# A change to a kernel

A Trainium2 kernel in raw Bass. Each change is traced through the code before it is run; then its result is given, and at the end why.

## The inputs

From the reference program:

~~~python
kernel_name = 'mk_decoder_preln_d2_seqx_r8_7fca3c'
~~~

The reference program's inputs, by name, type and shape:

~~~text
x: float32 [4, 256, 128]
ctx_1024: float32 [4, 256, 128]
mask_BxS2_ik0: int32 [4, 256]
L0_attn_wq: float32 [128, 128]
L0_attn_wk: float32 [128, 128]
L0_attn_wv: float32 [128, 128]
L0_xattn_Wq: float32 [128, 128]
L0_xattn_Wk: float32 [128, 128]
L0_xattn_Wv: float32 [128, 128]
L0_xattn_Wo: float32 [128, 128]
L0_xattn_W_bias: float32 [256, 256]
L0_ffn_w_gate: float32 [8, 128]
L0_ffn_w_in: float32 [8, 512, 128]
L0_ffn_w_out: float32 [8, 128, 512]
L1_attn_Wq: float32 [128, 128]
L1_attn_bq: float32 [128]
L1_attn_Wk: float32 [128, 128]
L1_attn_bk: float32 [128]
L1_attn_Wv: float32 [128, 128]
L1_attn_bv: float32 [128]
L1_attn_Wo: float32 [128, 128]
L1_attn_bo: float32 [128]
L1_xattn_WQ: float32 [128, 128]
L1_xattn_WK: float32 [128, 128]
L1_xattn_WV: float32 [128, 128]
L1_xattn_WO: float32 [128, 128]
L1_ffn_Wg: float32 [4, 128, 4]
L1_ffn_bg: float32 [4, 4]
L1_ffn_W1: float32 [4, 128, 512]
L1_ffn_b1: float32 [4, 512]
L1_ffn_W2: float32 [4, 512, 128]
L1_ffn_b2: float32 [4, 128]
~~~

## The kernel

This version passes the check below. Parts that the changes do not touch are left out, as marked.

~~~python
import concourse.bass as bass
from concourse import mybir
from contextlib import ExitStack
B, T, D = 4, 256, 128
H, DH = 16, 8
P = 128
NT = B * T // P
TPB = T // P
HALF = B * T // 2
HPG = 4
G = H // HPG
QUAD = P // HPG
MAXROW = 3 * DH
E0, F0 = 8, 512
E1, F1, R1 = 4, 512, 4
FC = F1 // P
LN_EPS, Z_EPS = 1e-5, 1e-6
class OwnOrder:
    def __init__(self, engine, semaphore):
        self.engine, self.semaphore, self.base, self.n = engine, semaphore, 0, 0
    def mark(self, instruction):
        instruction.then_inc(self.semaphore, 1)
        self.n += 1
    def wait(self):
        self.engine.wait_ge(self.semaphore, self.base + self.n)
    def step(self, instruction):
        self.mark(instruction)
        self.wait()
# ... lines 29 to 34 left out
def decoder_kernel(nc, w, out):
# ... lines 36 to 39 left out
    with ctx:
        def sb(name, shape, dt=f32):
            return ctx.enter_context(nc.sbuf_tensor(name, shape, dt))
        def sem(name):
            return ctx.enter_context(nc.semaphore(name))
        x = sb("x", [P, NT, D])
        ident = sb("ident", [P, P])
        identb = sb("identb", [P, P], bf16)
# ... lines 48 to 53 stand in the diff
        tie1 = sb("tie1", [P, E1, E1])
        wgate0 = sb("wgate0", [P, E0])
        wi0 = sb("wi0", [P, E0, F0 // P, D])
        wo0 = sb("wo0", [P, E0, F0 // P, D])
        wqkv1 = sb("wqkv1", [P, 3, D])
        bqkv1 = sb("bqkv1", [P, 3, D])
        wo1 = sb("wo1", [P, D])
# ... lines 61 to 70 left out
        v1_tok = sb("v1_tok", [P, NT, D])
# ... lines 72 to 99 left out
        xnT = sb("xnT", [P, B * T])
        big = sb("big", [P, 8192])
        bigr = sb("bigr", [P, 8192], f32r)
        ps = ctx.enter_context(nc.psum_tensor("ps", [P, 8, 512], f32))
# ... lines 104 to 108 left out
        rot2 = tuple(big[:, n:n + 1024].rearrange("p (a n) -> p a n", a=2) for n in (1024, 7168))
        ctx_max = big[:, 6144:6912].rearrange("p (m k d) -> p m k d", m=3, k=TPB)
# ... lines 111 to 114 left out
        km = bigr[:, 4096:8192].rearrange("p (h t) -> p h t", h=H)
        vaug = sb("vaug", [P, TPB, H, QUAD])
        nmax = sb("nmax", [P, TPB, G, P])
        prob = big[:, 0:4096].rearrange("p (s n) -> p s n", s=8)
        oT = big[:, 6144:7168].rearrange("p (g t) -> p g t", g=G)
        gt, eqt = (xn[:, n:n + 4, :].rearrange("p n d -> p (n d)") for n in (0, 4))
        we0 = big[:, 7168:8192].rearrange("p (e d) -> p e d", e=E0)
        ratio = big[:, 4096:5120]
        gate_q = big[:, 0:1024]
# ... lines 124 to 139 stand in the diff
        ghi = bigr[:, 0:4096].rearrange("p (u c n) -> p u c n", u=2, c=FC)
        glo = bigr[:, 4096:8192].rearrange("p (u c n) -> p u c n", u=2, c=FC)
        xhi, xlo = k1hi, k1lo
        oN = sb("oN", [P, TPB, D])
        odif = sb("odif", [P, TPB, D])
        vmean = sb("vmean", [P, B, D])
        mxq = sb("mxq", [P, 2, 2 * TPB, 32])
# ... lines 147 to 159 left out
        S = {}
        def s(name):
            if name not in S:
                S[name] = sem(name)
            return S[name]
        LAYERS = ("at0", "xa0", "ff0", "at1", "xa1", "ff1")
        def ln(L, each):
            return each * LAYERS.index(L)
        block = ctx.enter_context(nc.Block())
        def wait(engine, semaphore, value):
            if not isinstance(value, int) or value > 0:
                engine.wait_ge(semaphore, value)
# ... lines 172 to 176 left out
        def pipelined(engine, step, before_first=None, before_loop=None, beside={}):
# ... lines 178 to 197 left out
        def _(sp):
            def load(name, dst, src):
                sp.dma_start(dst, src).then_inc(s("ld_" + name), 16)
            load("x", x[:, :, :], w["x"].rearrange("(n p) d -> p n d", p=P))
            load("w0", w0[:, :, :], w["w0"])
            load("rope", rope[:, :, :], w["rope"])
            load("sel", sel, w["sel"])
            load("sel", one_row[:, :], w["one_row"])
            load("xa0", wx0[:, :, :], w["wx0"])
            load("xa0", wbiasT[:, :, :], w["wbiasT"])
            load("gate0", wgate0[:, :], w["wgate0"])
            load("gate0", tie0[:, :, :], w["tie0"].partition_broadcast(P))
            load("at1", wqkv1[:, :, :], w["wqkv1"])
            load("at1", bqkv1[:, :, :], w["bqkv1"].partition_broadcast(P))
            load("at1", wo1[:, :], w["wo1"])
            load("at1", bo1[:, :], w["bo1"].partition_broadcast(P))
# ... lines 214 to 219 stand in the diff
            load("xa1", mask_i[:, :], w["mask"])
            load("ff1", wg1[:, :, :], w["wg1"])
            load("ff1", bg1[:, :, :], w["bg1"].partition_broadcast(P))
            load("ff1", b1[:, :, :], w["b1"])
            load("ff1", b2[:, :], w["b2"])
            load("ff1", tie1[:, :, :], w["tie1"].partition_broadcast(P))
            load("ff1", sel_e[:, :, :], w["sel_e"])
            load("ff0", wi0[:, :, :, :], w["wi0"])
            load("ff0", wo0[:, :, :, :], w["wo0"])
            def attention_keys(L):
                def keys(b, g):
# ... lines 231 to 233 left out
                    sp.wait_ge(s(L + "_s"), H * b + HPG * g + HPG)
                    for j in range(HPG):
                        rows = slice(QUAD * j, QUAD * j + QUAD)
# ... lines 237 to 247 left out
            attention_keys("xa1")
            rows = out.rearrange("(n p) d -> p n d", p=P)
            for hf in range(2):
                n = slice(4 * hf, 4 * hf + 4)
                sp.wait_ge(s("final"), hf + 1)
                sp.dma_start(rows[:, n, :], x[:, n, :]).then_inc(s("stored"), 16)
            sp.wait_ge(s("stored"), 32)
        @block.gpsimd
        def _(pool):
            own = OwnOrder(pool, s("pool_own"))
            pool.sem_inc(s("ff1_pad"), 2)
            pool.memset(halfs[:, :], -0.5).then_inc(s("const"), 1)
            pool.memset(mean_w[:, :], 1.0 / T).then_inc(s("const"), 1)
            pool.memset(nmax[:, :, :, :], 0.0).then_inc(s("const"), 1)
            pool.memset(vaug[:, :, :, :], 0.0).then_inc(s("const"), 1)
            pool.memset(km[:, :, :].bitcast(f32), 0.0).then_inc(s("const"), 1)
# ... lines 264 to 281 stand in the diff
                pool.wait_ge(s("at0_rot"), 4 + 2 * (n + 1))
                pool.tensor_tensor(rot1[1][:, a, :], rot1[1][:, a, :], rot2[1][:, a, :], ALU.add).then_inc(s("at0_sum1"), 1)
            pool.wait_ge(s("ctx_mx"), 1)
            for k in range(TPB):
                pool.tensor_tensor(ek[:, k, :, :], ek[:, k, :, :],
                                   ctx_max[:, 2, k:k + 1, :].broadcast_to([P, B, D]), ALU.subtract).then_inc(s("ctx_kd"), 1)
# ... lines 288 to 294 left out
            attention_values("at0", v_tok)
            pool.wait_ge(s("ctx_ek"), 1)
            pool.tensor_tensor(ekv[:, :, :, :], ek[:, :, :, :], ekv[:, :, :, :], ALU.mult).then_inc(s("ctx_ekv"), 1)
            def ratios(hf):
# ... lines 299 to 301 left out
                pool.tensor_tensor(ratio[:, c], ratio[:, c], weights[:, c], ALU.mult).then_inc(s("xa0_rat"), 1)
# ... lines 303 to 307 left out
            def weights_rest(e):
                pool.wait_ge(s("w1_hi"), e + 1)
                pool.tensor_tensor(w1lo[:, e, :], w1f[:, e, :], w1hi[:, e, :].bitcast(f32), ALU.subtract
                                   ).then_inc(s("w1_lo"), 1)
                pool.tensor_tensor(w2lo[:, e, :, :], w2f[:, e, :, :], w2hi[:, e, :, :].bitcast(f32), ALU.subtract
                                   ).then_inc(s("w1_lo"), 1)
            weights_rest(0)
            for n in range(NT):
                pool.wait_ge(s("ff0_pa"), n + 1)
                pool.wait_ge(s("ff0_pd"), n + 1)
                pool.tensor_tensor(prod[:, n % 2, 0:4, :], prod[:, n % 2, 0:4, :], prod[:, n % 2, 4:8, :], ALU.add
# ... lines 319 to 352 stand in the diff
            def round_(r):
                for u in range(2 * E1):
                    U, hf = 2 * E1 * r + u, u // E1
                    c = slice(hf * HALF, hf * HALF + HALF)
                    pool.wait_ge(s("ff1_cmb"), 2 + U + 1)
                    pool.wait_ge(s("ff1_pad"), 2 + U)
                    pool.tensor_tensor(cur[:, c], cur[:, c], yw[:, u % 2, :], ALU.add).then_inc(s("ff1_pad"), 1)
            with pool.Fori(0, R1) as r:
                round_(r)
        @block.scalar
        def _(act):
            for L in ("at0", "xa1"):
# ... lines 365 to 374 left out
            def evacuate_xnT(L, hf, bank=None):
                act.wait_ge(s("ln_xT"), ln(L, 2) + hf + 1)
                act.activation(xnT[:, hf * HALF:hf * HALF + HALF], ps[:, bank or 6 + hf, :], ACT.Copy
                               ).then_inc(s("ln_xnT"), 1)
            def context(tiles):
                for n in tiles:
# ... lines 381 to 384 left out
                    act.activation(v1_tok[:, n, :], ps[:, 4 + n % 2, 2 * D:3 * D], ACT.Copy).then_inc(s("ctx_ev"), 1)
            def stacked_keys(L, b, gg, bank=7):
                act.wait_ge(s(L + "_kstk"), 2 * b + gg + 1)
                for g in (2 * gg, 2 * gg + 1):
                    wait(act, s(L + "_km%d" % g), 16 * HPG * b)
                act.activation(ks[:, 2 * gg:2 * gg + 2, :], ps[:, bank, :].rearrange("p (g t) -> p g t", g=2),
                               ACT.Identity, bias=one_row[:, :]).then_inc(s(L + "_ksev"), 1)
# ... lines 392 to 402 left out
            for hf in range(2):
                act.wait_ge(s("at0_v"), hf + 1)
                act.activation(v_tok[:, 4 * hf:4 * hf + 4, :], ps[:, 6 + hf, :].rearrange("p (n d) -> p n d", d=D),
                               ACT.Copy).then_inc(s("at0_vev"), 1)
# ... lines 407 to 410 left out
            def before_at0_scores():
                rotated(1)
                act.wait_ge(s("ctx_kd"), TPB)
                act.activation(ek[:, :, :, :], ek[:, :, :, :], ACT.Exp).then_inc(s("ctx_ek"), 1)
                act.wait_ge(s("ctx_kd"), TPB + 1)
                act.activation(expbT[:, :, :], expbT[:, :, :], ACT.Exp).then_inc(s("ctx_ek"), 1)
            def evacuate_aft_sums(hf):
                c = slice(hf * HALF, hf * HALF + HALF)
                act.wait_ge(s("xa0_dn"), 2 * hf + 1)
                act.activation(weights[:, c], ps[:, 2 * hf, :], ACT.Copy).then_inc(s("xa0_dne"), 1)
                act.wait_ge(s("xa0_dn"), 2 * hf + 2)
                act.activation(ratio[:, c], ps[:, 2 * hf + 1, :], ACT.Copy, scale=0.5).then_inc(s("xa0_dne"), 1)
            def attention(L, causal):
# ... lines 424 to 427 left out
                def step(k, b, follow):
                    if follow is None and not causal and k == AFT_STEP + 1:
                        evacuate_aft_sums(0)
                    if 7 <= k < H + 7:
                        h = k - 7
                        if there(b):
                            act.wait_ge(s(L + "_s"), H + H * b + h + 1)
                            if h % HPG == 0:
                                act.wait_ge(s(L + "_pv"), G + G * b + h // HPG - 1)
                            c = slice(P if causal else 0, TPB * T)
                            act.activation(prob[:, h % 8, c], ps[:, 2 + h % 2, c], ACT.Exp, scale=DH ** -0.5
                                           ).then_inc(s(L + "_exp"), 1)
                    if k in (5, 7) and there(b):
                        stacked_queries(b, 2 + k // 7)
                    if k in (12, 15) and follow:
                        stacked_queries(b + 1, k // 15)
                    if k in (8, 15) and follow and there(b):
                        stacked_keys(L, b + 1, int(k == 15))
                    if k in (17, 25) and there(b):
                        gg = k // 8 - 2
                        act.wait_ge(s(L + "_pv"), G + G * b + 2 * gg + 2)
                        act.activation(oT[:, 2 * gg:2 * gg + 2, :], ps[:, 4, :].rearrange("p (g t) -> p g t", g=2),
                                       ACT.Copy).then_inc(s(L + "_oT"), 1)
                    if causal and k == 30 and there(b):
                        act.wait_ge(s(L + "_onT"), b + 1)
                        act.activation(oNT[:, :, :], ps[:, 7, 0:TPB * P].rearrange("p (t n) -> p t n", t=TPB),
                                       ACT.Copy).then_inc(s(L + "_onTev"), 1)
# ... lines 455 to 463 left out
            for k in range(2):
                act.wait_ge(s("we_pe"), 4 * (k + 1))
                act.activation(we0[:, 4 * k:4 * k + 4, :], ps[:, 4 + k, :].rearrange("p (e d) -> p e d", d=D),
                               ACT.Copy).then_inc(s("we_ev"), 1)
            for hf in range(2):
                evacuate_xnT("ff0", hf)
            for hf in range(2):
                act.wait_ge(s("ctx_k1"), hf + 1)
                act.activation(k1hi[:, hf * HALF:hf * HALF + HALF], ps[:, 6 + hf, :], ACT.Copy).then_inc(s("ctx_hi"), 1)
# ... lines 473 to 475 left out
            def rounded_weights(experts):
                for e in experts:
                    act.activation(w1hi[:, e, :], w1f[:, e, :], ACT.Copy)
                    act.activation(w2hi[:, e, :, :], w2f[:, e, :, :], ACT.Copy).then_inc(s("w1_hi"), 1)
            act.wait_ge(s("ld_w1"), 32)
            rounded_weights(range(1))
            act.wait_ge(s("ff0_dif"), 1)
            act.activation(dif[:, :], dif[:, :], ACT.Tanh).then_inc(s("ff0_th"), 1)
            act.wait_ge(s("ff0_cw"), 1)
            for n in range(NT):
                act.wait_ge(s("ff0_y"), n + 1)
                if n >= 2:
                    act.wait_ge(s("ff0_red"), n - 1)
                for e in range(E0 // 2):
                    last = act.activation(prod[:, n % 2, e, :], ps[:, 2 * (n % 2), e * D:e * D + D], ACT.Copy,
# ... lines 491 to 520 stand in the diff
                act.wait_ge(s("xa1_q"), hf + 1)
                act.activation(qhi[:, 0, hf * HALF:hf * HALF + HALF], ps[:, hf, :], ACT.Copy).then_inc(s("xa1_hi"), 1)
            attention("xa1", True)
            def spread_weights(U, u):
                act.wait_ge(s("ff1_bcd"), U + 1)
                act.activation(cwb[:, u % 8, :], ps[:, 6, :], ACT.Copy).then_inc(s("ff1_cwb"), 1)
            def gelus(U, u):
                for c in range(FC):
# ... lines 529 to 531 left out
                    act.activation(gel[:, c, :], ps[:, c, :], ACT.Gelu_apprx_tanh,
                                   bias=b1[:, u % E1, c:c + 1]).then_inc(s("ff1_gel"), 1)
# ... lines 534 to 536 left out
            def gate_rows(Hf, hf, bank=7):
                act.wait_ge(s("ff1_ct"), Hf + 1)
                act.activation(cwT[:, hf, :], ps[0:2 * E1, bank, :], ACT.Copy).then_inc(s("ff1_ctev"), 1)
# ... lines 540 to 562 left out
        def _(dve):
            own = OwnOrder(dve, s("dve_own"))
# ... lines 565 to 572 left out
            def ln_stats(L, hf):
                tiles = range(4 * hf, 4 * hf + 4)
                own.wait()
                for n in tiles:
                    own.mark(v.bn_stats(stats[:, n, :], x[:, n, :]))
                own.wait()
                for n in tiles:
                    v.bn_aggr(mv[:, n, :], stats[:, n, :]).then_inc(s("ln_mv"), 1)
            def ln_normalise(L, hf):
                dve.wait_ge(s("ln_rstd"), ln(L, 2) + hf + 1)
                for n in range(4 * hf, 4 * hf + 4):
                    v.tensor_scalar(xn[:, n, :], x[:, n, :], mv[:, n, 0:1], rstd[:, n:n + 1], ALU.subtract, ALU.mult
                                    ).then_inc(s("ln_xn"), 1)
# ... lines 586 to 600 left out
            def rotated_sum(n, a):
                dve.wait_ge(s("at0_rot"), 2 * (n + 1))
                v.tensor_tensor(rot1[0][:, a, :], rot1[0][:, a, :], rot2[0][:, a, :], ALU.add).then_inc(s("at0_sum"), 1)
# ... lines 604 to 620 left out
            def reciprocal_weights(hf):
                c = slice(hf * HALF, hf * HALF + HALF)
                dve.wait_ge(s("xa0_dne"), 2 * hf + 1)
                v.reciprocal(weights[:, c], weights[:, c]).then_inc(s("xa0_rec"), 1)
            def attention(L, causal, next_layer, beside={}):
                def step(k, b, follow):
# ... lines 627 to 635 left out
                    if k < H:
                        dve.wait_ge(s(L + "_mx"), H * b + k + 1)
# ... lines 638 to 647 left out
                    if k in (27, 28):
# ... lines 649 to 651 left out
                        v.reciprocal(rs[:, t, :].unsqueeze(2), o[:, :, DH:DH + 1]).then_inc(s(L + "_rs"), 1)
# ... lines 653 to 655 left out
                        if causal:
# ... lines 657 to 661 left out
                            v.scalar_tensor_tensor(oN[:, t, :], odif[:, t, :], maskf[:, ds(TPB * b + t, 1)],
                                                   oN[:, t, :], ALU.mult, ALU.add).then_inc(s(L + "_on"), 1)
                        else:
                            on.then_inc(s(L + "_on"), 1)
                            dve.wait_ge(s(L + "_on"), 1 + TPB * b + t + 1)
                            xb = x[:, ds(TPB * b + t, 1), :]
                            v.tensor_tensor(xb, xb, oN[:, t:t + 1, :], ALU.add).then_inc(s(L + "_res"), 1)
                    if causal and k == 31:
                        dve.wait_ge(s(L + "_wo"), b + 1)
                        xb = x[:, ds(TPB * b, TPB), :]
# ... lines 672 to 674 left out
                dve.wait_ge(s(L + "_res"), TPB * B + TPB)
# ... lines 676 to 686 left out
            for hf in range(2):
                dve.wait_ge(s("xa0_o"), hf + 1)
                xb = x[:, 4 * hf:4 * hf + 4, :]
# ... lines 690 to 718 left out
            gates_before(ps[:, 4, 0:NT * E0].rearrange("p (n e) -> p n e", e=E0), None, tie0[:, :, :], NT, E0
                         ).then_inc(s("ff0_dif"), 1)
            dve.wait_ge(s("ff0_th"), 1)
            v.scalar_tensor_tensor(cw[:, :], dif[:, :], 1.0, selh[:, :], ALU.add, ALU.mult).then_inc(s("ff0_cw"), 1)
            dve.wait_ge(s("ff0_cw"), 1)
            for n in range(NT + 1):
                if n < NT:
                    dve.wait_ge(s("ff0_y"), n + 1)
                    v.tensor_tensor(prod[:, n % 2, 4:8, :], ps[:, 2 * (n % 2) + 1, :].rearrange("p (e d) -> p e d", d=D),
                                    cw[:, n * E0 + 4:n * E0 + 8].unsqueeze(2).broadcast_to([P, E0 // 2, D]), ALU.mult
                                    ).then_inc(s("ff0_pd"), 1)
                if n >= 1:
                    m = n - 1
                    dve.wait_ge(s("ff0_ps"), m + 1)
                    v.tensor_reduce(yT[:, m * D:m * D + D], prod[:, m % 2, 0:4, :].rearrange("p e d -> p d e"), AX.X, ALU.add
                                    ).then_inc(s("ff0_red"), 1)
                    dve.wait_ge(s("ff0_red"), m + 1)
                    own.mark(v.tensor_tensor(x[:, m, :], x[:, m, :], yT[:, m * D:m * D + D], ALU.add))
                    if m == NT // 2:
                        ln_stats("at1", 0)
            def k1_rest():
                for hf in range(2):
                    c = slice(hf * HALF, hf * HALF + HALF)
                    dve.wait_ge(s("ctx_hi"), hf + 1)
                    v.tensor_tensor(k1lo[:, c], ps[:, 6 + hf, :], k1hi[:, c].bitcast(f32), ALU.subtract
# ... lines 744 to 816 stand in the diff
            dve.wait_ge(s("ld_xa1"), 64)
            dve.wait_ge(s("ld_ff1"), 6 * 16)
            own.mark(v.tensor_copy(sel_er[:, :, :], sel_e[:, :, :]))
            own.mark(v.tensor_scalar(maskf[:, :], mask_i[:, :], 0, None, ALU.not_equal))
            own.wait()
# ... lines 822 to 826 left out
            cur = xnT
            def split_cur(hf):
                c = slice(hf * HALF, hf * HALF + HALF)
                own.step(v.tensor_copy(xhi[:, c], cur[:, c]))
# ... lines 831 to 836 left out
            def first_gates():
                dve.wait_ge(s("ln_xnT"), ln("ff1", 2) + 1)
# ... lines 839 to 859 left out
            def combine(U, u):
# ... lines 861 to 863 left out
                v.scalar_tensor_tensor(yw[:, u % 2, :], ps[:, 4 + u % 2, :], b2[:, u % E1:u % E1 + 1], cwb[:, u, :],
                                       ALU.add, ALU.mult).then_inc(s("ff1_cmb"), 1)
            def add_experts(hf):
                dve.wait_ge(s("fin_T"), hf + 1)
                xb = x[:, 4 * hf:4 * hf + 4, :]
                v.tensor_tensor(xb, xb, ps[:, hf, :].rearrange("p (n d) -> p n d", d=D), ALU.add).then_inc(s("final"), 1)
# ... lines 870 to 895 left out
            dve.wait_ge(s("ln_xnT"), ln("ff1", 2) + 2)
# ... lines 897 to 904 left out
        def _(pe):
            for L in ("at0", "xa1"):
                pe.sem_inc(s(L + "_pv"), G)
                pe.sem_inc(s(L + "_s"), H)
            pe.sem_inc(s("ff1_dn"), 2)
            def transpose_xn(L, hf, bank=None):
                for i in range(4):
                    n = 4 * hf + i
                    pe.wait_ge(s("ln_xn"), ln(L, NT) + n + 1)
                    last = pe.transpose(ps[:, bank or 6 + hf, i * P:i * P + P], xn[:, n, :], ident[:, :])
                last.then_inc(s("ln_xT"), 1)
# ... lines 916 to 921 left out
            def rotary_projections(hf):
                c = slice(hf * HALF, hf * HALF + HALF)
                for n, k in enumerate((2, 3, 0, 1)):
                    if hf:
                        pe.wait_ge(s("at0_rot"), n + 1)
                    pe.matmul(ps[:, k, :], w0[:, k, :], xnT[:, c], start=True, stop=True).then_inc(s("at0_qk"), 1)
# ... lines 928 to 933 left out
            pe.wait_ge(s("ln_xnT"), ln("at0", 2) + 1)
            rotary_projections(0)
            for hf in range(2):
                pe.wait_ge(s("ln_xnT"), ln("at0", 2) + hf + 1)
# ... lines 938 to 957 left out
            def attention(L, causal, k_hi, k_lo, before_first=None, before_loop=None, aft_sums=None,
# ... lines 959 to 963 left out
                def stack_keys(b, g):
                    if g % 2 == 0:
                        pe.wait_ge(s(L + "_ksev"), 2 * b + g // 2 + 1)
                        wait(pe, s(L + "_on"), 1 + TPB * (b - 2 + g // 2))
                        if causal:
                            wait(pe, s(L + "_res"), TPB + TPB * (b - 2 + g // 2))
                    stack(1, b, g, 7, k_hi, k_lo, s(L + "_kstk"))
                def step(k, b, follow):
                    now = there(b)
                    if aft_sums and follow is None and k == AFT_STEP:
                        pe.wait_ge(s(L + "_red"), 2 + H * B)
                        aft_sums(0)
                    if k < H and now:
# ... lines 977 to 981 left out
                        pe.wait_ge(s(L + "_red"), H * b + h + 1)
# ... lines 983 to 990 left out
                    if k in (5, 9, 13, 17) and now:
                        g = (k - 5) // 4
                        pe.wait_ge(s(L + "_red"), 2 + H * b + HPG * g + HPG)
# ... lines 994 to 997 left out
                    if 7 <= k < H + 7 and now:
# ... lines 999 to 1001 left out
                        pe.wait_ge(s(L + "_exp"), H * b + h + 1)
# ... lines 1003 to 1010 left out
                    if 12 <= k < 28 and k % HPG < TPB and now:
                        g, t = (k - 12) // HPG, k % HPG
                        if t == 0:
# ... lines 1014 to 1016 left out
                            pe.wait_ge(s(L + "_exp"), 2 + H * b + HPG * g + HPG)
# ... lines 1018 to 1072 left out
            for hf in range(2):
                transpose_xn("xa0", hf)
                pe.wait_ge(s("ln_xnT"), ln("xa0", 2) + hf + 1)
# ... lines 1076 to 1094 left out
            pe.wait_ge(s("ln_xnT"), ln("ff0", 2) + 2)
            for n in range(NT):
                last = pe.matmul(ps[:, 4, n * E0:n * E0 + E0], xnT[:, n * P:n * P + P], wgate0[:, :], start=True, stop=True)
# ... lines 1098 to 1102 left out
            for b in range(B):
                for k in range(TPB):
                    last = pe.matmul(ps[:, 5, b * D:b * D + D], mean_w[:, :], v1_tok[:, TPB * b + k, :],
                                     start=(k == 0), stop=(k == TPB - 1))
            last.then_inc(s("ctx_vm"), 1)
            for n in range(NT):
                if n >= 2:
                    pe.wait_ge(s("ff0_pa"), n - 1)
                    pe.wait_ge(s("ff0_pd"), n - 1)
                for k in range(2):
# ... lines 1113 to 1180 stand in the diff
            pe.wait_ge(s("xa1_ksev"), 1 + 2)
            for hf in range(2):
                transpose_xn("xa1", hf)
                pe.wait_ge(s("ln_xnT"), ln("xa1", 2) + hf + 1)
                pe.matmul(ps[:, hf, :], wx1[:, 0, :], xnT[:, hf * HALF:hf * HALF + HALF], start=True, stop=True
                          ).then_inc(s("xa1_q"), 1)
            pe.wait_ge(s("xa1_lo"), 1)
            cur = xnT
# ... lines 1189 to 1200 left out
            def first_logits():
                pe.wait_ge(s("ld_ff1"), 6 * 16)
                pe.wait_ge(s("ln_xnT"), ln("ff1", 2) + 1)
# ... lines 1204 to 1271 left out
            pe.wait_ge(s("xa1_res"), TPB + TPB * B)
            pe.wait_ge(s("ln_xnT"), ln("ff1", 2) + 2)
# ... lines 1274 to 1277 left out
def shape_constants():
# ... lines 1279 to 1284 left out
    sign = np.where(np.arange(D) % 2 == 0, -1, 1).astype(f)
    c["rope"] = np.ascontiguousarray(np.stack([np.cos(angle)[:, pair].T, np.sin(angle)[:, pair].T * sign[:, None]], 1)).astype(f)
    sel = np.zeros((P, 2, G, 2, P), f)
    for g in range(G):
        for j in range(HPG):
            for d in range(DH):
                src = (HPG * g + j) * DH + d
                for side, parts in enumerate(((0, 1, 0), (0, 0, 1))):
                    for copy, part in enumerate(parts):
                        sel[src, side, g, part, QUAD * j + DH * copy + d] = 1
    c["sel"] = sel
    c["one_row"] = (np.arange(P) % QUAD == MAXROW).astype(f).reshape(P, 1)
    row, col = np.arange(P)[:, None], np.arange(P)[None, :]
    later_key, earlier_query = np.where(col > row, -1e9, 0), np.where(row > col, -1e9, 0)
    c["tri"] = np.stack([later_key, np.full((P, P), -1e9), earlier_query], 1).astype(np.dtype("bfloat16"))
# ... lines 1300 to 1305 stand in the diff
    for n, E in (("tie0", E0), ("tie1", E1)):
        c[n] = (np.arange(E)[None, :] < np.arange(E)[:, None]).astype(f)
    c["sel_e"] = np.ascontiguousarray(np.broadcast_to(
        (np.arange(2 * E1)[:, None] % E1 == np.arange(E1)[None, :])[:, :, None], (2 * E1, E1, P))).astype(f)
    return c
def laid_out(a):
    import numpy as np
    T_ = lambda m: np.ascontiguousarray(np.asarray(m).T)
    swap = np.arange(D) ^ 1
    w = {
        "x": np.asarray(a["x"]).reshape(B * T, D),
        "ctxT": T_(np.asarray(a["ctx_1024"]).reshape(B * T, D)),
# ... lines 1318 to 1352 left out
~~~

## The check

Each version is built for the chip and then run in the instruction-level simulator with its race detector on. The run must end, and the outputs must be finite and agree with the reference within bounds. A version can fail by a data race, a semaphore race, a deadlock, NaN or inf, wrong values, a read of memory that it has not written, or a refusal by the build. The simulator fills memory that was never written with NaN and refuses most reads of bytes that still belong to an earlier tile.

## Change 1, to the kernel above

~~~diff
--- before.py
+++ after.py
@@ -48,6 +48,8 @@
         trib = sb("trib", [P, TPB + 1, P], bf16)
         one_row = sb("one_row", [P, 1])
         sincos = sb("sincos", [P, TPB, 2])
+        turn = sb("turn", [P, TPB, 2, P])
+        first_row = sb("first_row", [P, P])
         diag = sb("diag", [P, P])
         diag_h = sb("diag_h", [P, H])
         tie0 = sb("tie0", [P, E0, E0])
@@ -124,16 +126,17 @@
         weights = big[:, 5120:6144]
         yT = big[:, 2048:3072]
         prod = big[:, 0:2048].rearrange("p (i e d) -> p i e d", i=2, e=E0)
-        qkv = big[:, 0:1536].rearrange("p (i t c) -> p i t c", i=2, t=TPB)
-        kc = big[:, 1536:2048].rearrange("p (i t c) -> p i t c", i=2, t=TPB)
+        qk1 = big[:, 0:1024].rearrange("p (i t c) -> p i t c", i=2, t=TPB)
+        qk1c = big[:, 1024:2048].rearrange("p (i t c) -> p i t c", i=2, t=TPB)
         rv = big[:, 2048:3080].rearrange("p (i t c) -> p i t c", i=2, t=TPB)
-        qT = big[:, 3080:4104].rearrange("p (i a c) -> p i a c", i=2, a=2)
-        bd = big[:, 4104:4680].rearrange("p (a c) -> p a c", a=2)
-        part = big[:, 4680:4968].rearrange("p (a c) -> p a c", a=2)
-        comb = big[:, 4968:5256].rearrange("p (a c) -> p a c", a=2)
-        att2 = big[:, 5256:5512].rearrange("p (a c) -> p a c", a=2)
-        att = big[:, 5512:5768].rearrange("p (t c) -> p t c", t=TPB)
-        attT = big[:, 5768:6792]
+        qT = big[:, 3080:5128].rearrange("p (i a t z n) -> p i a t z n", i=2, a=2, t=TPB, z=2)
+        bd = big[:, 5128:5704].rearrange("p (a c) -> p a c", a=2)
+        att2 = big[:, 5704:6216].rearrange("p (t a c) -> p t a c", t=TPB, a=2)
+        att = big[:, 6216:6728].rearrange("p (i t c) -> p i t c", i=2, t=TPB)
+        attT = big[:, 6728:7752]
+        den = big[:, 7752:7816].rearrange("p (t a h) -> p t a h", t=TPB, a=2)
+        KV, QT, OUT = 2, 4, 6
+        AT = 2 * (D + H)
         gel = big[:, 0:2048].rearrange("p (s n) -> p s n", s=4)
         cwb = big[:, 2048:6144].rearrange("p (u n) -> p u n", u=8)
         yw = big[:, 6144:7168].rearrange("p (u n) -> p u n", u=2)
@@ -214,6 +217,7 @@
             load("at1", sincos[:, :, :], w["sincos"])
             load("at1", diag[:, :], w["diag"])
             load("at1", diag_h[:, :], w["diag_h"])
+            load("at1", turn[:, :, :, :], w["turn"])
             load("xa1", wx1[:, :, :], w["wx1"])
             load("xa1", trib[:, :, :], w["tri"])
             load("xa1", identb[:, :], w["identb"])
@@ -264,18 +268,22 @@
             pool.wait_ge(s("const"), 5)
             pool.memset(vaug[:, :, :, DH:DH + 1], 1.0).then_inc(s("const"), 1)
             pool.wait_ge(s("const"), 6)
+            pool.memset(first_row[:, :], 0.0).then_inc(s("at1_row"), 1)
+            pool.wait_ge(s("at1_row"), 1)
+            pool.memset(first_row[0:1, :], 1.0).then_inc(s("at1_row"), 1)
             def rstds(L, hf):
                 n = slice(4 * hf, 4 * hf + 4)
                 pool.wait_ge(s("ln_mv"), ln(L, NT) + 4 * hf + 4)
                 own.step(pool.tensor_scalar(vare[:, n], mv[:, n, 1], LN_EPS, None, ALU.add))
                 pool.tensor_tensor(rstd[:, n], vare[:, n], halfs[:, n], ALU.pow).then_inc(s("ln_rstd"), 1)
-            def attention_values(L, vals):
-                with pool.Fori(0, B) as b:
+            def attention_values(L, vals, after=lambda b: None):
+                for b in range(B):
                     for g in range(G):
                         pool.wait_ge(s(L + "_pv"), G * b + g + 1)
                         pool.tensor_copy(vaug[:, :, HPG * g:HPG * g + HPG, 0:DH],
                                          vals[:, ds(TPB * b, TPB), HPG * DH * g:HPG * DH * (g + 1)]
                                          .rearrange("p k (h d) -> p k h d", d=DH)).then_inc(s(L + "_vaug"), 1)
+                    after(b)
             for hf in range(2):
                 rstds("at0", hf)
             for n, a in enumerate((1, 0)):
@@ -319,34 +327,15 @@
                                    ).then_inc(s("ff0_ps"), 1)
             for hf in range(2):
                 rstds("at1", hf)
-            pool.wait_ge(s("ld_at1"), 7 * 16)
+            pool.wait_ge(s("ld_at1"), 8 * 16)
             for i in range(2):
-                pool.tensor_copy(rv[:, i, :, 2 * D:2 * D + 2], sincos[:, :, :])
+                pool.tensor_copy(rv[:, i, :, 2 * D:2 * D + 2], sincos[:, :, :]).then_inc(s("at1_rvc"), 1)
             pool.wait_ge(s("ln_xn"), ln("at1", NT) + NT)
             pool.tensor_tensor(x[:, :, :], x[:, :, :], bo1[:, :].unsqueeze(1).broadcast_to([P, NT, D]), ALU.add
                                ).then_inc(s("at1_bo"), 1)
-            def values(b):
-                i = b % 2
-                pool.wait_ge(s("at1_qe"), TPB * (b + 1))
-                if b >= 2:
-                    pool.wait_ge(s("at1_kv"), b - 1)
-                for t in range(TPB):
-                    for a in range(2):
-                        last = pool.tensor_scalar(rv[:, i, t, a * D:a * D + D], qkv[:, i, t, 2 * D:3 * D],
-                                                  sincos[:, t, a:a + 1], None, ALU.mult)
-                last.then_inc(s("at1_rv"), 1)
-            values(0)
-            for b in range(B):
-                pool.wait_ge(s("at1_nrm"), b + 1)
-                pool.tensor_scalar(kc[:, b % 2, :, :], qkv[:, b % 2, :, D:2 * D], -1.0, 1.0, ALU.mult, ALU.add
-                                   ).then_inc(s("at1_kc"), 1)
-                if b + 1 < B:
-                    values(b + 1)
-            for e in range(1, E1):
-                weights_rest(e)
             for hf in range(2):
                 rstds("xa1", hf)
-            attention_values("xa1", v1_tok)
+            attention_values("xa1", v1_tok, lambda b: weights_rest(b + 1) if b + 1 < E1 else None)
             for hf in range(2):
                 rstds("ff1", hf)
             cur = xnT
@@ -491,30 +480,61 @@
                                           scale=cw[:, n * E0 + e:n * E0 + e + 1])
                 last.then_inc(s("ff0_pa"), 1)
             rounded_weights(range(1, E1))
-            for hf in range(2):
-                evacuate_xnT("at1", hf)
+            def turned_values(b):
+                if b >= 2:
+                    act.wait_ge(s("at1_kv"), 2 * (b - 1))
+                for t in range(TPB):
+                    act.wait_ge(s("at1_qkv"), TPB * b + t + 1)
+                    for z in range(2):
+                        last = act.activation(rv[:, b % 2, t, z * D:z * D + D], ps[:, t, 2 * D:3 * D], ACT.Copy,
+                                              scale=sincos[:, t, z:z + 1])
+                last.then_inc(s("at1_rv"), 1)
             def exponentials(b):
                 act.wait_ge(s("at1_sub"), b + 1)
-                act.activation(qkv[:, b % 2, :, 0:2 * D], qkv[:, b % 2, :, 0:2 * D], ACT.Exp).then_inc(s("at1_ex"), 1)
-            def queries(b):
-                act.wait_ge(s("at1_qT"), b + 1)
+                act.activation(qk1[:, b % 2, :, :], qk1[:, b % 2, :, :], ACT.Exp).then_inc(s("at1_ex"), 1)
+            def complements(b):
+                act.wait_ge(s("at1_nrm"), b + 1)
                 if b >= 2:
-                    act.wait_ge(s("at1_out"), TPB * (b - 1))
-                act.activation(qT[:, b % 2, 0, :], ps[:, 6, 0:T], ACT.Copy)
-                act.activation(qT[:, b % 2, 1, :], ps[:, 6, 0:T], ACT.Copy, scale=-1.0, bias=1.0).then_inc(s("at1_qTe"), 1)
+                    act.wait_ge(s("at1_kv"), 2 * (b - 1))
+                act.activation(qk1c[:, b % 2, :, :], qk1[:, b % 2, :, :], ACT.Copy, scale=-1.0, bias=1.0
+                               ).then_inc(s("at1_cmp"), 1)
+            def queries(b, a):
+                act.wait_ge(s("at1_qT"), 2 * b + a + 1)
+                if b >= 2:
+                    act.wait_ge(s("at1_out"), b - 1)
+                act.activation(qT[:, b % 2, a, :, :, :], ps[:, QT + a, :].rearrange("p (t z n) -> p t z n", t=TPB, z=2),
+                               ACT.Copy).then_inc(s("at1_qTe"), 1)
             def result(b):
                 act.wait_ge(s("at1_aT"), b + 1)
-                act.activation(attT.rearrange("p (l b) -> p b l", b=B)[:, b, :], ps[:, 7, 0:T], ACT.Copy
-                               ).then_inc(s("at1_aTe"), 1)
+                act.activation(attT.rearrange("p (t l b) -> p b t l", t=TPB, b=B)[:, b, :, :], ps[:, OUT:OUT + TPB, AT:AT + P],
+                               ACT.Copy).then_inc(s("at1_aTe"), 1)
+            act.wait_ge(s("ld_at1"), 8 * 16)
+            evacuate_xnT("at1", 0, QT)
+            turned_values(0)
+            evacuate_xnT("at1", 1, QT + 1)
             exponentials(0)
+            turned_values(1)
+            complements(0)
+            queries(0, 0)
             exponentials(1)
-            queries(0)
-            for b in range(B):
-                if b + 2 < B:
-                    exponentials(b + 2)
-                if b + 1 < B:
-                    queries(b + 1)
-                result(b)
+            queries(0, 1)
+            complements(1)
+            turned_values(2)
+            queries(1, 0)
+            exponentials(2)
+            queries(1, 1)
+            result(0)
+            turned_values(3)
+            complements(2)
+            queries(2, 0)
+            exponentials(3)
+            queries(2, 1)
+            result(1)
+            complements(3)
+            queries(3, 0)
+            queries(3, 1)
+            result(2)
+            result(3)
             first_stacked_keys("xa1")
             for hf in range(2):
                 evacuate_xnT("xa1", hf)
@@ -744,73 +764,74 @@
                                     ).then_inc(s("ctx_lo"), 1)
             ln_stats("at1", 1)
             ln_normalise("at1", 0)
+            ln_normalise("at1", 1)
             k1_rest()
-            ln_normalise("at1", 1)
-            dve.wait_ge(s("ld_at1"), 7 * 16)
+            dve.wait_ge(s("ld_at1"), 8 * 16)
             def project(b):
                 i = b % 2
-                for t in range(TPB):
-                    n = TPB * b + t
-                    dve.wait_ge(s("at1_qkv"), n + 1)
-                    v.tensor_tensor(qkv[:, i, t, :], ps[:, n % 2, 0:3 * D], bqkv1[:, :, :].rearrange("p a d -> p (a d)"),
-                                    ALU.add).then_inc(s("at1_qe"), 1)
-                dve.wait_ge(s("at1_qe"), TPB * (b + 1))
-                heads = qkv[:, i, :, 0:2 * D].rearrange("p t (g d) -> p t g d", d=DH)
+                dve.wait_ge(s("at1_qkv"), TPB * (b + 1))
+                if b >= 2:
+                    dve.wait_ge(s("at1_kv"), 2 * (b - 1))
+                heads = ps[:, 0:TPB, 0:2 * D].rearrange("p t (g d) -> p t g d", d=DH)
                 own.step(v.tensor_reduce(mxq[:, i, 0:TPB, :], heads, AX.X, ALU.max))
-                v.tensor_tensor(heads, heads, mxq[:, i, 0:TPB, :].unsqueeze(3).broadcast_to([P, TPB, 2 * H, DH]),
+                v.tensor_tensor(qk1[:, i, :, :].rearrange("p t (g d) -> p t g d", d=DH), heads,
+                                mxq[:, i, 0:TPB, :].unsqueeze(3).broadcast_to([P, TPB, 2 * H, DH]),
                                 ALU.subtract).then_inc(s("at1_sub"), 1)
             def normalise(b):
                 i = b % 2
                 dve.wait_ge(s("at1_ex"), b + 1)
-                heads = qkv[:, i, :, 0:2 * D].rearrange("p t (g d) -> p t g d", d=DH)
+                heads = qk1[:, i, :, :].rearrange("p t (g d) -> p t g d", d=DH)
                 sums = sumq[:, i, 0:TPB, :]
                 own.step(v.tensor_reduce(sums, heads, AX.X, ALU.add))
                 own.step(v.reciprocal(sums, sums))
                 v.tensor_tensor(heads, heads, sums.unsqueeze(3).broadcast_to([P, TPB, 2 * H, DH]), ALU.mult
                                 ).then_inc(s("at1_nrm"), 1)
             def blocks(b):
-                dve.wait_ge(s("at1_kv"), b + 1)
                 if b >= 1:
-                    dve.wait_ge(s("at1_out"), TPB * b)
+                    dve.wait_ge(s("at1_out"), b)
                 for a in range(2):
+                    dve.wait_ge(s("at1_kv"), 2 * b + a + 1)
                     halves = bd[:, a, :].rearrange("p (z c) -> p z c", z=2)
-                    v.tensor_tensor(halves[:, :, 0:D], ps[:, 4 + a, 0:2 * D].rearrange("p (z c) -> p z c", z=2),
+                    v.tensor_tensor(halves[:, :, 0:D], ps[:, KV + a, 0:2 * D].rearrange("p (z c) -> p z c", z=2),
                                     diag[:, :].unsqueeze(1).broadcast_to([P, 2, D]), ALU.mult)
                     last = v.tensor_tensor(halves[:, :, D:D + H],
-                                           ps[:, 4 + a, 2 * D:2 * D + 2].unsqueeze(2).broadcast_to([P, 2, H]),
+                                           ps[:, KV + a, 2 * D:2 * D + 2].unsqueeze(2).broadcast_to([P, 2, H]),
                                            diag_h[:, :].unsqueeze(1).broadcast_to([P, 2, H]), ALU.mult)
                 last.then_inc(s("at1_bd"), 1)
             def outputs(b):
+                dve.wait_ge(s("at1_out"), b + 1)
+                if b >= 2:
+                    dve.wait_ge(s("at1_aT"), b - 1)
+                both = ps[:, OUT:OUT + TPB, 0:AT].rearrange("p t (a c) -> p t a c", a=2)
+                own.step(v.tensor_scalar(den[:, :, :, :], both[:, :, :, D:D + H], Z_EPS, None, ALU.max))
+                own.step(v.reciprocal(den[:, :, :, :], den[:, :, :, :]))
                 for t in range(TPB):
-                    dve.wait_ge(s("at1_out"), TPB * b + t + 1)
-                    if b >= 1 and t == 0:
-                        dve.wait_ge(s("at1_aT"), b)
-                    own.step(v.tensor_scalar(part[:, :, :], ps[:, 2:4, 0:D + H], sincos[:, t, 0:1], None, ALU.mult))
-                    v.scalar_tensor_tensor(comb[:, :, :], ps[:, 2:4, D + H:2 * (D + H)], sincos[:, t, 1:2],
-                                           part[:, :, :], ALU.mult, ALU.add).then_inc(s("at1_comb"), 1)
-                    dve.wait_ge(s("at1_comb"), TPB * b + t + 1)
-                    z = comb[:, :, D:D + H]
-                    own.step(v.tensor_scalar(z, z, Z_EPS, None, ALU.max))
-                    own.step(v.reciprocal(z, z))
-                    own.step(v.tensor_tensor(att2[:, :, :].rearrange("p a (h d) -> p a h d", d=DH),
-                                             comb[:, :, 0:D].rearrange("p a (h d) -> p a h d", d=DH),
-                                             z.unsqueeze(3).broadcast_to([P, 2, H, DH]), ALU.mult))
-                    v.tensor_tensor(att[:, t, :], att2[:, 0, :], att2[:, 1, :], ALU.add).then_inc(s("at1_att"), 1)
+                    own.mark(v.tensor_tensor(att2[:, t, :, :].rearrange("p a (h d) -> p a h d", d=DH),
+                                             both[:, t, :, 0:D].rearrange("p a (h d) -> p a h d", d=DH),
+                                             den[:, t, :, :].unsqueeze(3).broadcast_to([P, 2, H, DH]), ALU.mult))
+                own.wait()
+                v.tensor_tensor(att[:, b % 2, :, :], att2[:, :, 0, :], att2[:, :, 1, :], ALU.add).then_inc(s("at1_att"), 1)
             project(0)
+            normalise(0)
             project(1)
-            normalise(0)
-            for b in range(B):
-                if b + 1 < B:
-                    normalise(b + 1)
-                blocks(b)
-                if b + 2 < B:
-                    project(b + 2)
-                outputs(b)
+            normalise(1)
+            blocks(0)
+            project(2)
+            outputs(0)
+            normalise(2)
+            blocks(1)
+            project(3)
+            outputs(1)
+            normalise(3)
+            blocks(2)
+            outputs(2)
+            blocks(3)
+            outputs(3)
             dve.wait_ge(s("at1_bo"), 1)
             for hf in range(2):
                 dve.wait_ge(s("at1_wo"), hf + 1)
                 xb = x[:, 4 * hf:4 * hf + 4, :]
-                own.mark(v.tensor_tensor(xb, xb, ps[:, hf, :].rearrange("p (n d) -> p n d", d=D), ALU.add))
+                own.mark(v.tensor_tensor(xb, xb, ps[:, KV + hf, :].rearrange("p (n d) -> p n d", d=D), ALU.add))
                 ln_stats("xa1", hf)
             for hf in range(2):
                 ln_normalise("xa1", hf)
@@ -1113,68 +1134,92 @@
                     last = pe.matmul(ps[:, 2 * (n % 2) + k, :], xnT[:, n * P:n * P + P], we0[:, 4 * k:4 * k + 4, :],
                                      start=True, stop=True)
                 last.then_inc(s("ff0_y"), 1)
-            pe.wait_ge(s("ctx_lo"), 2)
             pe.wait_ge(s("ctx_vme"), 1)
-            pe.wait_ge(s("ld_at1"), 7 * 16)
-            transpose_xn("at1", 0)
+            pe.wait_ge(s("ff0_dif"), 1)
+            pe.wait_ge(s("ld_at1"), 8 * 16)
+            pe.wait_ge(s("at1_row"), 2)
+            transpose_xn("at1", 0, QT)
             def qkv_tiles(b):
+                if b == 0:
+                    pe.wait_ge(s("ff0_pa"), NT)
+                    pe.wait_ge(s("ff0_pd"), NT)
+                else:
+                    pe.wait_ge(s("at1_sub"), b)
+                    pe.wait_ge(s("at1_rv"), b)
                 for t in range(TPB):
                     n = TPB * b + t
                     pe.wait_ge(s("ln_xnT"), ln("at1", 2) + n // 4 + 1)
-                    if n >= 2:
-                        pe.wait_ge(s("at1_qe"), n - 1)
-                    pe.matmul(ps[:, n % 2, 0:3 * D], xnT[:, n * P:n * P + P], wqkv1[:, :, :], start=True, stop=True
+                    pe.matmul(ps[:, t, 0:3 * D], xnT[:, n * P:n * P + P], wqkv1[:, :, :], start=True, stop=False)
+                    pe.matmul(ps[:, t, 0:3 * D], first_row[:, :], bqkv1[:, :, :], start=False, stop=True
                               ).then_inc(s("at1_qkv"), 1)
-            def keys_values(b):
-                i = b % 2
-                pe.wait_ge(s("at1_nrm"), b + 1)
-                if b >= 1:
-                    pe.wait_ge(s("at1_qTe"), b)
+            def turned_queries(b, a):
+                if b == 0:
+                    pe.wait_ge(s("ln_xnT"), ln("at1", 2) + 2)
                 else:
-                    pe.wait_ge(s("ln_xnT"), ln("at1", 2) + 2)
+                    pe.wait_ge(s("at1_qTe"), 2 * b + a - 1)
+                rows = (qk1, qk1c)[a]
                 for t in range(TPB):
-                    last = pe.transpose(ps[:, 6, t * P:t * P + P], qkv[:, i, t, 0:D], ident[:, :])
+                    last = pe.matmul(ps[:, QT + a, t * 2 * P:(t + 1) * 2 * P], rows[:, b % 2, t, 0:D], turn[:, t, :, :],
+                                     start=True, stop=True)
                 last.then_inc(s("at1_qT"), 1)
-                pe.wait_ge(s("at1_rv"), b + 1)
-                pe.wait_ge(s("at1_kc"), b + 1)
+            def keys_values(b, a):
                 if b >= 1:
                     pe.wait_ge(s("at1_bd"), b)
-                for a in range(2):
-                    for t in range(TPB):
-                        keys = (qkv[:, i, t, D:2 * D], kc[:, i, t, :])[a]
-                        last = pe.matmul(ps[:, 4 + a, 0:2 * D + 2], keys, rv[:, i, t, :],
-                                         start=(t == 0), stop=(t == TPB - 1))
+                rows = (qk1, qk1c)[a]
+                for t in range(TPB):
+                    last = pe.matmul(ps[:, KV + a, 0:2 * D + 2], rows[:, b % 2, t, D:2 * D], rv[:, b % 2, t, :],
+                                     start=(t == 0), stop=(t == TPB - 1))
                 last.then_inc(s("at1_kv"), 1)
-            qkv_tiles(0)
-            transpose_xn("at1", 1)
-            qkv_tiles(1)
-            keys_values(0)
-            for b in range(B):
-                i = b % 2
-                if b + 2 < B:
-                    qkv_tiles(b + 2)
+            def plain_side(b):
+                pe.wait_ge(s("at1_nrm"), b + 1)
+                turned_queries(b, 0)
+                pe.wait_ge(s("at1_rv"), b + 1)
+                keys_values(b, 0)
+            def complement_side(b):
+                pe.wait_ge(s("at1_cmp"), b + 1)
+                turned_queries(b, 1)
+                keys_values(b, 1)
+            def attend(b):
                 pe.wait_ge(s("at1_bd"), b + 1)
-                pe.wait_ge(s("at1_qTe"), b + 1)
-                for t in range(TPB):
-                    if TPB * b + t >= 1:
-                        pe.wait_ge(s("at1_comb"), TPB * b + t)
-                    for a in range(2):
-                        last = pe.matmul(ps[:, 2 + a, 0:2 * (D + H)], qT[:, i, a, t * P:t * P + P], bd[:, a, :],
-                                         start=True, stop=True)
-                    last.then_inc(s("at1_out"), 1)
-                    if t == 0 and b + 1 < B:
-                        keys_values(b + 1)
-                pe.wait_ge(s("at1_att"), TPB * (b + 1))
+                pe.wait_ge(s("at1_qTe"), 2 * b + 2)
                 if b >= 1:
                     pe.wait_ge(s("at1_aTe"), b)
+                else:
+                    pe.wait_ge(s("ctx_lo"), 2)
                 for t in range(TPB):
-                    last = pe.transpose(ps[:, 7, t * P:t * P + P], att[:, t, :], ident[:, :])
+                    for a in range(2):
+                        for z in range(2):
+                            last = pe.matmul(ps[:, OUT + t, a * (D + H):(a + 1) * (D + H)], qT[:, b % 2, a, t, z, :],
+                                             bd[:, a, z * (D + H):(z + 1) * (D + H)], start=(z == 0), stop=(z == 1))
+                last.then_inc(s("at1_out"), 1)
+            def feature_rows(b):
+                pe.wait_ge(s("at1_att"), b + 1)
+                for t in range(TPB):
+                    last = pe.transpose(ps[:, OUT + t, AT:AT + P], att[:, b % 2, t, :], ident[:, :])
                 last.then_inc(s("at1_aT"), 1)
+            qkv_tiles(0)
+            transpose_xn("at1", 1, QT + 1)
+            qkv_tiles(1)
+            pe.wait_ge(s("at1_rvc"), 2)
+            plain_side(0)
+            complement_side(0)
+            for b in range(1, B):
+                if b + 1 < B:
+                    qkv_tiles(b + 1)
+                if b >= 2:
+                    feature_rows(b - 2)
+                plain_side(b)
+                attend(b - 1)
+                complement_side(b)
+            feature_rows(B - 2)
+            attend(B - 1)
+            feature_rows(B - 1)
             pe.wait_ge(s("at1_aTe"), B)
             for hf in range(2):
                 for n in range(4):
                     r = 4 * hf + n
-                    last = pe.matmul(ps[:, hf, n * D:n * D + D], attT[:, r * P:r * P + P], wo1[:, :], start=True, stop=True)
+                    last = pe.matmul(ps[:, KV + hf, n * D:n * D + D], attT[:, r * P:r * P + P], wo1[:, :],
+                                     start=True, stop=True)
                 last.then_inc(s("at1_wo"), 1)
             stack_first_keys("xa1", k1hi[:, :], k1lo[:, :])
             pe.wait_ge(s("ld_xa1"), 64)
@@ -1300,6 +1345,7 @@
     c["identb"] = np.eye(P, dtype=np.dtype("bfloat16"))
     idx = (f(np.pi / 2) * np.arange(1, T + 1, dtype=f) / f(T)).astype(f)
     c["sincos"] = np.ascontiguousarray(np.stack([np.sin(idx), np.cos(idx)], 1).reshape(TPB, P, 2).transpose(1, 0, 2)).astype(f)
+    c["turn"] = np.ascontiguousarray(np.eye(P, dtype=f)[:, None, None, :] * c["sincos"][:, :, :, None]).astype(f)
     head = np.arange(D) // DH
     c["diag"] = (head[:, None] == head[None, :]).astype(f)
     c["diag_h"] = (head[:, None] == np.arange(H)[None, :]).astype(f)
~~~

### Trace

1. Hunks in order.
   - New SBUF `turn` (2048 B per partition) and `first_row` (512 B).
   - `big` is re-cut: `qk1` 0:1024, `qk1c` 1024:2048, `rv` 2048:3080, `qT` 3080:5128, `bd` to 5704, `att2` to 6216, `att` to 6728, `attT` to 7752, `den` to 7816.
   - PSUM roles: KV=2,3; QT=4,5; OUT=6,7; AT=288.
   - One more `ld_at1` load, and the `turn` constant.
   - Pool: `first_row`, unrolled `attention_values`, `at1_rvc`; `values` and `kc` removed, `weights_rest` moved.
   - ACT: `turned_values`, `complements`, `queries(b, a)`, `result`.
   - DVE: `project`, `normalise`, `blocks`, `outputs`, new order.
   - PE: bias by matmul, new tiles and waits, `wo` into banks 2,3.

2. Load count. `at1` loads are wqkv1, bqkv1, wo1, bo1, sincos, diag, diag_h and turn: 8, against waits of `8 * 16`. `turn` is `eye[:,None,None,:] * sincos[:,:,:,None]`, shape (128,2,2,128), equal to its tile. SBUF grows by 2560 B; the total cannot be formed.

3. Are old tenants of `big` gone? `prod` (0:2048) and `yT` (2048:3072) are last touched by DVE at m=7. `ln_stats("at1", 1)` begins with `own.wait()`, and `ln_normalise` follows it. PE's transpose needs `ln_xn`, then `ln_xnT`, then `at1_qkv`, before `qk1` or `rv` data are written. Pool's `rv` columns 256:258 follow `rstds("at1", 1)`, which needs the `ln_mv` increments issued after the same wait. `we0` (7168:8192) is read by the `ff0_y` matmuls; `attT` and `den` come after later PE matmuls, and matmuls complete in order. Clean.

4. PSUM takeover. Bank 4 held the gate logits; PE waits `ff0_dif`, incremented after DVE's gate work. Bank 5 held the mean; PE waits `ctx_vme`. Banks 0 to 3 held expert outputs; `qkv_tiles(0)` waits `ff0_pa` and `ff0_pd` at 8. Banks 6,7 held k1; the moved `ctx_lo >= 2` stands in `attend(0)` before the first write there. `evacuate_xnT(..., QT)` gives banks 4 and 5, and `turned_queries(0, a)` waits for both evacuations.

5. Bias matmul: `first_row` has ones only in partition 0, so the product adds `bqkv1[0, n]` to every row. PE waits `at1_row >= 2`, and Pool waits 1 between the two memsets. start=True then start=False on the same 384 columns accumulates correctly.

6. Turned queries: `rows.T @ turn` gives [feature, (z n)] = q times sin or cos of token n, 256 columns at t*256, filling one bank. `bd` halves hold z=0 sin and z=1 cos with 144 columns each; `attend` sums z by start/stop. The group for a=1 clears bits after group a=0 has finished, which loses no data. Columns 0:288 hold both sides and 288:416 the transpose, within 512. `attT` index (t*128+l)*4+b equals the former (l b) order.

7. Counts. `at1_kv` rises twice per b: `blocks` waits 2b+a+1; buffers reused at b=2 wait 2, at b=3 wait 4. `turned_queries(b, a)` waits 2b+a-1: (1,0) waits 1, (3,1) waits 6, the evacuation of (b-1,a). `qT` reuse at b=2 waits `at1_out >= 1`. `att` reuse at b=2 waits `at1_aT >= 1`, at b=3 waits 2. `bd` at b waits `at1_out >= b`. Each names the last reader. `complements(b-2)` reads `qk1` too; PE's complement side waits `at1_cmp` before its `at1_kv`, so `project(b)` is ordered behind ACT.

8. Could three queues lock? First trips: qkv 2, rv 1, sub 1, ex 1, qkv 4, nrm 1, rv 2, cmp 1, sub 2, then qT/kv 1 and 2, qTe 1, ex 2, qTe 2, nrm 2, cmp 2. PE `qkv_tiles(2)` gives qkv 6; ACT rv 3; DVE bd 1, sub 3. PE plain(1), `attend(0)` out 1, complement(1) kv 4. ACT qTe 3, ex 3, qTe 4; DVE att 1, nrm 3, bd 2. PE qkv 8, aT 1; DVE sub 4; ACT aTe 1, rv 4, cmp 3; PE kv 5, out 2, kv 6; ACT qTe 5, ex 4, qTe 6; DVE att 2, nrm 4, bd 3. PE aT 2, qT 7, kv 7; ACT aTe 2, cmp 4, qTe 7; PE out 3, kv 8; DVE att 3, bd 4; ACT qTe 8; PE aT 3; ACT aTe 3; PE out 4; DVE att 4; PE aT 4; ACT aTe 4. All drain.

9. Bank sharing among engines. In OUT, DVE reads columns 0:288 and ACT reads 288:416. `attend(b)` waits `at1_aTe >= b`, so DVE's read of b follows ACT's of b-1; `feature_rows(b)` waits `at1_att`, so ACT's read of b follows DVE's. QT and KV each have one reader, gated before each rewrite. Banks 0,1 have two: `turned_values` (ACT, columns 256:384) waits `at1_qkv`, and `project` (DVE, columns 0:256) waits `at1_qkv` too. Nothing orders these reads. PE's next write waits on `at1_sub` and `at1_rv`, so no write meets either read. The Trainium skill's PSUM page says that even ACT-read with DVE-read on one bank and quadrant raises a collision on silicon. The check is a simulator with a race detector, and two reads change no bytes; whether it counts them is not shown. This stays an open risk.

10. Same-engine order on DVE: `mxq`, `sums` and `den` are followed by `own.step`; the `att2` products are marked and waited for. Each op has at most one PSUM input, and patterns have at most three free dims. ACT Copy with a `[P, 1]` scale occurs already in ff0, and Copy with scale -1 and bias 1 in the old `queries`.

11. Pool. Unrolling keeps the waits G*b+g+1. `weights_rest(1..3)` follow the batches b=0..2 and need `w1_hi`, incremented by ACT before at1. The `w1_lo` waits are in left-out lines; nothing printed needs them before xa1 attention. Pool's `x += bo1` waits all `ln_xn`, and DVE waits `at1_bo`.

12. Tail. `wo` writes banks 2,3 after `at1_aTe >= 4`, which implies `blocks(3)` finished. Bank 7 for stacked keys is free by the same chain, and banks 0,1 for `xa1_q` are behind `ln_xn` of xa1.

13. Weighing. No unordered write, miscount or wrong index turned up. The riskiest new access is the paired ACT/DVE read of banks 0,1; its rewrite is closed by `at1_sub` and `at1_rv`, while the read-read pair is a possible B. A pass is the likelier forecast.

Verdict before the run: it passes the check (chance of passing: 64 in 100).

### Result

The version failed with a data race.

~~~text
PsumBankConflict: PSUM bank conflict (core 0): DVE READ(ps) and the earlier Activation READ(ps) both use PSUM bank 0, partitions 0-31, and nothing orders them: the earlier instruction is Activation instruction #192 and engine DVE is only synchronized with Activation instructions through #190.
Prior Instruction I-869 : ACT Activation out=[dt.float32@big_set+2176:[[8192, 128], [1, 128]]] in=[dt.float32@ps_set+256:[[4096, 128], [1, 128]], 0, dt.float32@sincos_set+1:[[4, 128], [1, 1]], 0] func=ActivationFunctionType.Copy 
Current Instruction I-2041 : DVE TensorReduce wait:S[at1_qkv]>=2 out=[dt.float32@mxq_set:[[256, 128], [1, 64]]] in=[dt.float32@ps_set:[[4096, 128], [512, 2], [8, 32], [1, 8]]] op=AluOpType.max axis=AxisListType.X  update:S[dve_own]++1
Prior Instruction Traceback:
  File 
~~~

## Trying a fix

Step 9 found this fault: in PSUM bank 0, the `TensorReduce` I-2041 of `project` waits only for `at1_qkv` >= 2, so it can meet Activation instruction #192 of `turned_values`, I-869. DVE needs `at1_rv` >= b + 1, the increment after ACT's last read of both banks.

~~~diff
--- before.py
+++ after.py
@@ -771,4 +771,5 @@
                 i = b % 2
                 dve.wait_ge(s("at1_qkv"), TPB * (b + 1))
+                dve.wait_ge(s("at1_rv"), b + 1)
                 if b >= 2:
                     dve.wait_ge(s("at1_kv"), 2 * (b - 1))
~~~

Each `project(b)` now follows all of `turned_values(b)`, and PE's `at1_sub` and `at1_rv` waits order both before the next batch. The new wait closes no cycle: `turned_values(2)` needs `at1_cmp`-gated `at1_kv` 2, and `turned_values(3)` follows `result(0)`, whose `at1_att` 1 comes before `project(3)`. The other shared banks look ordered. A fault in operand shapes, a same-engine hazard or left-out lines may still have been hidden. Chance of passing: 77 in 100.

The patched version passed the check.

The run confirms that the wait on `at1_rv` removes the race, though the patched version was not run on a chip. The patch cures the fault: `project(b)` reads banks 0 and 1 after ACT has read both. It gives up the overlap of those reads and holds `project(b)` behind ACT's queue. The reverse wait, on `at1_sub` in `turned_values`, is another place for the order.

## Why change 1 failed

Accesses by any two engines to one PSUM bank and quadrant collide when they overlap in time, reads against reads included, even at disjoint columns; the rule is in the Trainium skill's PSUM page. Before the change DVE alone read banks 0 and 1 in the `at1` projections, copying Q, K and V into `qkv`, from which Pool took V; the change makes ACT read V from these banks itself. A chip would be harmed: status 1004 and mostly wrong read data when the two overlap in time.

The trace in hindsight. Step 9 found the exact pair: "Nothing orders these reads", and it cited the skill's rule. It then left the matter open because "two reads change no bytes", and step 13 forecast a pass. That forecast leaned on a race detector that looks only at changed bytes, which nothing in the check's text says; the run shows that the detector also reports two unordered reads of one PSUM bank.

Step 13's "No unordered write, miscount or wrong index turned up" is true but does not support a pass, since an unordered pair of reads was already enough. Step 9 is right that `at1_sub` and `at1_rv` gate PE's rewrite, but that orders PE against each reader, not the readers against each other within a batch. The patched version adds that missing order. Step 9's OUT-bank orderings hold as argued.

To carry over. When a change lets a second engine read a PSUM bank directly, check that something orders the two readers or that they use different banks or quadrants; disjoint columns, or a shared wait on the producer, do not separate them.
